# A change to a kernel

A Trainium2 kernel in raw Bass. Each change is traced through the code before it is run; then its result is given, and at the end why.

## The inputs

From the reference program:

~~~python
kernel_name = 'mk_vit_tower_d1_tok_img768_r4_ecd18a'
~~~

The reference program's inputs, by name, type and shape:

~~~text
x: float32 [2, 32, 128, 128]
L0_tok_conv_w: float32 [128, 32, 8, 8]
L0_tok_conv_b: float32 [128]
L0_tok_ln1_g: float32 [2, 128]
L0_tok_ln1_b: float32 [2, 128]
L0_tok_qkv_w: float32 [2, 128, 1536]
L0_tok_out_w: float32 [2, 512, 128]
L0_tok_out_b: float32 [2, 128]
L0_tok_ln2_g: float32 [2, 128]
L0_tok_ln2_b: float32 [2, 128]
L0_tok_ff1_w: float32 [2, 128, 512]
L0_tok_ff1_b: float32 [2, 512]
L0_tok_ff2_w: float32 [2, 512, 128]
L0_tok_ff2_b: float32 [2, 128]
L0_tok_lnf_g: float32 [128]
L0_tok_lnf_b: float32 [128]
L0_tok_head_w: float32 [128, 192]
L0_tok_head_b: float32 [192]
L0_attn_W_qkv: float32 [192, 576]
L0_attn_W_out: float32 [192, 192]
L0_attn_b_out: float32 [192]
L0_ffn_w_fc: float32 [768, 192]
L0_ffn_b_fc: float32 [768]
L0_ffn_w_proj: float32 [192, 768]
L0_ffn_b_proj: float32 [192]
L0_ffn_alpha_e: float32 [3]
L0_ffn_alpha_r: float32 [3]
~~~

## The kernel

This version passes the check below. Parts that the changes do not touch are left out, as marked.

~~~python
from contextlib import ExitStack
import numpy as np
import concourse.bass as bass
from concourse import mybir
F32 = mybir.dt.float32
F32R = mybir.dt.float32r
ALU = mybir.AluOpType
ACT = mybir.ActivationFunctionType
AX_X = mybir.AxisListType.X
P = 128
IMAGES, LAYERS = 2, 2
CHANNELS, SIDE, PATCH = 32, 128, 8
TOKENS = (SIDE // PATCH) ** 2
TILES = TOKENS // P
D = 128
KCONV = CHANNELS * PATCH * PATCH // P
HEADS, DH = 8, 64
INNER = HEADS * DH
PAIRS = INNER // P
FF = 512
FC = FF // P
E = 192
EC = 96
ECH = E // EC
EA, EB = 128, 64
HG = 6
KVW = EC + HG
H3, D3 = 12, 16
HMAX = 768
HC = HMAX // P
EMBED, RATIO = (96, 144, 192), (2, 3, 4)
MIX = len(EMBED) * len(RATIO)
SEG = 48
HSEG, ESEG = HMAX // SEG, E // SEG
EPS_LN, EPS_Z = 1e-5, 1e-6
STEPS = IMAGES * LAYERS
COL = {}
for _name, _n in (("conv_b", 1), ("ln1_g", LAYERS), ("ln1_b", LAYERS), ("ln2_g", LAYERS), ("ln2_b", LAYERS),
                  ("ff1_b", LAYERS * FC), ("lnf_g", 1), ("lnf_b", 1), ("b_fc", HC)):
    COL[_name] = (sum(n for _, n in COL.values()), _n)
NCOL = sum(n for _, n in COL.values())
ROW, _at = {}, 0
for _name, _n in (("out_b", LAYERS * D), ("ff2_b", LAYERS * D), ("head_b", E), ("b_out", E), ("b_proj", E)):
    ROW[_name] = _at
# ... lines 45 to 51 stand in the diff
    with ExitStack() as ctx:
        def sb(name, shape, dt=F32):
            return ctx.enter_context(nc.sbuf_tensor(name, shape, dt))
        def sem(name):
            return ctx.enter_context(nc.semaphore(name))
        def per_image(name, shape, dt=F32):
            return [sb(f"{name}{i}", shape, dt) for i in range(IMAGES)]
        def parts(name, shape):
            return sb(f"{name}_hi", shape, F32R), sb(f"{name}_lo", shape, F32R)
        small_sb = sb("small_sb", [P, P + KVW + NCOL])
        ident = small_sb[:, 0:P]
        headmask = small_sb[0:EC, P:P + KVW]
# ... lines 64 to 70 stand in the diff
        qkvw = [sb(f"qkvw{l}", [P, 3 * INNER]) for l in range(LAYERS)]
        qkw_parts = [parts(f"qkw{l}", [P, 2 * INNER]) for l in range(LAYERS)]
        ff1w_parts = [parts(f"ff1w{l}", [P, FF]) for l in range(LAYERS)]
        aqkvw = sb("aqkvw", [P, ECH, 3 * E])
        fcw = sb("fcw", [P, ECH, HMAX])
        aqkvw_parts = parts("aqkvw", [P, ECH, 3 * E])
        fcw_parts = parts("fcw", [P, ECH, HMAX])
        restw = [sb(f"restw{l}", [P, PAIRS * D + FF + FC * D]) for l in range(LAYERS)]
        rows_sb = sb("rows_sb", [P, NROW])
        mix_sb = sb("mix_sb", [MIX, HMAX + E + EB + HSEG + ESEG + 2])
        mix_at = np.cumsum([0, HMAX, E + EB, HSEG, ESEG, 1, 1])
        mask_h, mask_e, mask_hseg, mask_eseg, alpha_e, alpha_r = (
            mix_sb[:, int(a):int(b)] for a, b in zip(mix_at[:-1], mix_at[1:]))
        projw = sb("projw", [P, HC, E])
        headw = sb("headw", [P, E])
        aoutw = sb("aoutw", [EC, ECH, E])
        ones = sb("ones", [P, E])
        minus_half = sb("minus_half", [P, TILES])
        alpha = sb("alpha", [MIX, P])
        alpha_mask_e = sb("alpha_mask_e", [MIX, E + EB])
        alpha_eseg = sb("alpha_eseg", [MIX, ESEG + 1])
        fc_mix = sb("fc_mix", [P, ECH, HSEG])
        proj_mix = sb("proj_mix", [P, HC, ESEG + 1])
        fcb = sb("fcb", [P, HC])
        projb = sb("projb", [P, E])
        head_row = sb("head_row", [P, E])
        def outw(l, p):
            return restw[l][:, p * D:(p + 1) * D]
        def ff1w(l):
            return restw[l][:, PAIRS * D:PAIRS * D + FF]
        def ff2w(l, c):
            at = PAIRS * D + FF + c * D
            return restw[l][:, at:at + D]
        def bias_row(name, n=0, width=D):
            at = ROW[name] + n * width
            return rows_sb[:, at:at + width]
        x = per_image("x", [P, TILES, D])
        xb = per_image("xb", [P, TILES, D])
# ... lines 109 to 126 left out
        kexp = sb("kexp", [P, PAIRS, TOKENS])
        ktok = sb("ktok", [P, TILES, INNER])
        q = sb("q", [P, TILES, INNER])
        qn = sb("qn", [P, TILES, INNER])
        qT = sb("qT", [P, TILES, INNER])
        ykey = sb("ykey", [P, INNER])
        ctxbd = sb("ctxbd", [P, PAIRS, P])
        cw = sb("cw", [P, PAIRS, D])
        hid = sb("hid", [P, FC, TOKENS])
        spare = embed_sb[:].rearrange("p c n -> p (c n)")
# ... lines 137 to 144 left out
        hid3 = [patches1_sb[:, HC * i:HC * (i + 1), :] for i in range(IMAGES)]
        v3 = per_image("v3", [P, TILES, ECH, KVW])
        kv3 = per_image("kv3", [EC, ECH, KVW])
        den3 = per_image("den3", [P, TILES, H3])
        z3 = per_image("z3", [P, TILES, H3])
        qT3 = [patches1_sb[0:EC, IMAGES * HC + ECH * i:IMAGES * HC + ECH * (i + 1), :] for i in range(IMAGES)]
        attT3 = [qkvw[0][0:EC, i * ECH * TOKENS:(i + 1) * ECH * TOKENS].rearrange("p (c t) -> p c t", c=ECH)
                 for i in range(IMAGES)]
        outs_at = att_at + IMAGES * TILES * E
        outs = [spare[:, outs_at + i * TILES * E:outs_at + (i + 1) * TILES * E].rearrange("p (t n) -> p t n", t=TILES)
                for i in range(IMAGES)]
        bank = [ctx.enter_context(nc.psum_tensor(f"bank{i}", [P, 512], F32)) for i in range(8)]
        HROW_BANK = bank[6]
        CONV_BANK = [(bank[1], bank[5]), (bank[3], bank[6])]
        MIX_BANK = [bank[7], bank[0]]
        TURN1_BANK = [bank[4], bank[2], bank[3], bank[2]]
        TURN2_BANK = [bank[4], bank[6], bank[7], bank[4]]
        Q_BANK = [(bank[7], bank[1]), (bank[4], bank[3]), (bank[5], bank[1]), (bank[6], bank[2])]
        K_BANK = [(bank[5], bank[4]), (bank[6], bank[1]), (bank[3], bank[0]), (bank[3], bank[5])]
        KT_BANK = [(bank[2], bank[1]), (bank[0], bank[6]), (bank[4], bank[7]), (bank[5], bank[1])]
        QT_BANK = [(bank[5], bank[7]), (bank[0], bank[5]), (bank[3], bank[0]), (bank[7], bank[0])]
        ATT_BANK = [(bank[4], bank[3]), (bank[3], bank[7]), (bank[2], bank[2]), (bank[5], bank[2])]
        FF1_BANK = [(bank[4], bank[7]), (bank[0], bank[5]), (bank[4], bank[2]), (bank[5], bank[3])]
        FF2_BANK = [(bank[3], bank[0]), (bank[6], bank[4]), (bank[0], bank[7]), (bank[5], bank[4])]
        YK_BANK = [bank[4], bank[1], bank[4], bank[4]]
        CTX_BANK = [bank[7], bank[2], bank[0], bank[6]]
        CW_BANK = [bank[2], bank[6], bank[3], bank[3]]
        TURNF_BANK = [bank[6], bank[4]]
        HEAD_BANK = [bank[2], bank[7]]
        TURN3_BANK = [bank[2], bank[0]]
        TURN3_REST_BANK = [bank[7], bank[6]]
        TURN4_BANK = [bank[3], bank[5]]
        TURN4_REST_BANK = [bank[4], bank[1]]
        V3_BANK = [bank[3], bank[0]]
        CTX3_BANK = [bank[1], bank[6]]
        Q3_BANK = [bank[6], bank[3]]
        NUM3_BANK = [bank[1], bank[6]]
        AT3_BANK = [bank[5], bank[1]]
        ATT3_BANK = [bank[2], bank[7]]
        QK3_BANK = [(bank[5], bank[1]), (bank[3], bank[7])]
# ... lines 185 to 193 stand in the diff
            sem(n) for n in ("centred3", "centred_last", "coefficients_ready", "context3_done", "context3_ready", "context_block_ready_act",))
        context_block_ready_dve, context_done, context_out_done, context_scaled_ready, conv_done, denominator3_ready = (
            sem(n) for n in ("context_block_ready_dve", "context_done", "context_out_done", "context_scaled_ready", "conv_done", "denominator3_ready",))
        deviation1_ready, deviation2_ready, deviation3_ready, deviation4_ready, deviation_last_ready, fc3_done = (
            sem(n) for n in ("deviation1_ready", "deviation2_ready", "deviation3_ready", "deviation4_ready", "deviation_last_ready", "fc3_done",))
        ff1_done, ff1_weight_low, ff2_done, ff_in_high, ff_in_low, ff_in_ready = (
            sem(n) for n in ("ff1_done", "ff1_weight_low", "ff2_done", "ff_in_high", "ff_in_low", "ff_in_ready",))
        gelu3_ready, gelu_ready, h_and_proj_bias, h_mid, h_ready, head_done = (
            sem(n) for n in ("gelu3_ready", "gelu_ready", "h_and_proj_bias", "h_mid", "h_ready", "head_done",))
        head_in_ready, high3, high4, inverse3_ready, k_done, k_exp_ready = (
            sem(n) for n in ("head_in_ready", "high3", "high4", "inverse3_ready", "k_done", "k_exp_ready",))
        k_inverse_ready, k_max_ready, k_tokens_act, k_tokens_dve, k_turned, key_weight_high = (
            sem(n) for n in ("k_inverse_ready", "k_max_ready", "k_tokens_act", "k_tokens_dve", "k_turned", "key_weight_high",))
        key_weight_low0, keys_of_y_done, keys_of_y_ready_act, keys_of_y_ready_dve, last_turned, low3 = (
            sem(n) for n in ("key_weight_low0", "keys_of_y_done", "keys_of_y_ready_act", "keys_of_y_ready_dve", "last_turned", "low3",))
        low4, mean1_ready, mean2_ready, mean3_ready, mean4_ready, mean_last_ready = (
            sem(n) for n in ("low4", "mean1_ready", "mean2_ready", "mean3_ready", "mean4_ready", "mean_last_ready",))
        moments1_done, moments2_done, moments3_done, moments4_done, moments_done, moments_last_done = (
            sem(n) for n in ("moments1_done", "moments2_done", "moments3_done", "moments4_done", "moments_done", "moments_last_done",))
        normalised2, normalised4, numerators3_done, out3_done, out_ready, phi3_exp_ready = (
            sem(n) for n in ("normalised2", "normalised4", "numerators3_done", "out3_done", "out_ready", "phi3_exp_ready",))
        phi3_plus_one_ready, phi3_ready, proj3_done, proj_masks_ready, q3_columns, q3_turned = (
            sem(n) for n in ("phi3_plus_one_ready", "phi3_ready", "proj3_done", "proj_masks_ready", "q3_columns", "q3_turned",))
        q_columns_act, q_done, q_exp_ready, q_inverse_ready, q_max_ready, q_normalised = (
            sem(n) for n in ("q_columns_act", "q_done", "q_exp_ready", "q_inverse_ready", "q_max_ready", "q_normalised",))
        q_shifted, q_sum_ready, q_turned, qk3_done, query_weight_high, rest_high3 = (
            sem(n) for n in ("q_shifted", "q_sum_ready", "q_turned", "qk3_done", "query_weight_high", "rest_high3",))
        rest_high4, turned3, turned4, v3_done, v3_ready, x_and_ff2_bias = (
            sem(n) for n in ("rest_high4", "turned3", "turned4", "v3_done", "v3_ready", "x_and_ff2_bias",))
        x_mid, x_new, x_ready, xn_turned, y_high, y_low = (
            sem(n) for n in ("x_mid", "x_new", "x_ready", "xn_turned", "y_high", "y_low",))
        y_ready, y_turned = (
            sem(n) for n in ("y_ready", "y_turned",))
        consts_set = sem("consts_set")
        stored = sem("stored")
        block = ctx.enter_context(nc.Block())
        @block.sync
# ... lines 231 to 266 stand in the diff
            sp.wait_ge(out_ready, 3)
            store(1, 0)
            sp.wait_ge(out_ready, 4)
            store(1, 1)
            sp.wait_ge(stored, 16 * TILES * IMAGES)
        @block.tensor
        def _(pe):
            def warm_up(dst, n):
                for _ in range(n):
                    mm = nc.tensor.matmul(dst[:, 0:E], ones[:, 0:P], ones[:], start=True, stop=True)
                return mm
            def conv(i, first, last):
                for c in range(first, last):
                    for t in range(TILES):
# ... lines 281 to 290 stand in the diff
                return mm
            def turn3(dst, dst_rest, src):
                for t in range(TILES):
                    nc.tensor.transpose(dst[:, t * P:(t + 1) * P], src[:, t, 0:EA], ident)
                    mm = nc.tensor.transpose(dst_rest[0:EB, t * P:(t + 1) * P], src[:, t, EA:E], ident)
                return mm
            def q_high(s, t):
                l, i = divmod(s, IMAGES)
                for part in range(2):
                    mm = nc.tensor.matmul(Q_BANK[s][t][:], yT_hi[i][:, t * P:(t + 1) * P],
                                          qkw_parts[l][part][:, 0:INNER], start=(part == 0), stop=False)
                return mm
            def q_low(s, t):
                l, i = divmod(s, IMAGES)
                return nc.tensor.matmul(Q_BANK[s][t][:], yT_lo[i][:, t * P:(t + 1) * P],
                                        qkw_parts[l][0][:, 0:INNER], start=False, stop=True)
            def k_high(s, c):
                l, i = divmod(s, IMAGES)
                for part in range(2):
                    mm = nc.tensor.matmul(K_BANK[s][c // 2][:, (c % 2) * TOKENS:(c % 2 + 1) * TOKENS],
                                          qkw_parts[l][part][:, INNER + c * P:INNER + (c + 1) * P], yT_hi[i][:],
                                          start=(part == 0), stop=False)
                return mm
            def k_low(s, c):
                l, i = divmod(s, IMAGES)
                return nc.tensor.matmul(K_BANK[s][c // 2][:, (c % 2) * TOKENS:(c % 2 + 1) * TOKENS],
                                        qkw_parts[l][0][:, INNER + c * P:INNER + (c + 1) * P], yT_lo[i][:],
                                        start=False, stop=True)
            def turn_k(s, t, half):
                for c in (2 * half, 2 * half + 1):
                    mm = nc.tensor.transpose(KT_BANK[s][t][:, c * P:(c + 1) * P], kexp[:, c, t * P:(t + 1) * P], ident)
                return mm
            def turn_q(s, t):
                for c in range(PAIRS):
                    mm = nc.tensor.transpose(QT_BANK[s][t][:, c * P:(c + 1) * P], qn[:, t, c * P:(c + 1) * P], ident)
                return mm
            def keys_of_y(s, t):
                return nc.tensor.matmul(YK_BANK[s][:], y[s % IMAGES][:, t, :], ktok[:, t, :],
                                        start=(t == 0), stop=(t == TILES - 1))
            def context(s, half):
                for p in (2 * half, 2 * half + 1):
                    at = 2 * INNER + p * P
                    mm = nc.tensor.matmul(CTX_BANK[s][:, p * P:(p + 1) * P], qkvw[s // IMAGES][:, at:at + P],
                                          ykey[:, p * P:(p + 1) * P], start=True, stop=True)
                return mm
            def context_out(s):
                for p in range(PAIRS):
                    mm = nc.tensor.matmul(CW_BANK[s][:, p * D:(p + 1) * D], ctxbd[:, p, :], outw(s // IMAGES, p),
                                          start=True, stop=True)
                return mm
            def attend(s, t, half):
                for c in (2 * half, 2 * half + 1):
                    mm = nc.tensor.matmul(ATT_BANK[s][t][:, 0:D], qT[:, t, c * P:(c + 1) * P], cw[:, c, :],
                                          start=(c == 0), stop=(c == PAIRS - 1))
                return mm
            def ff1_high(s, c):
                l, i = divmod(s, IMAGES)
                for part in range(2):
                    mm = nc.tensor.matmul(FF1_BANK[s][c // 2][:, (c % 2) * TOKENS:(c % 2 + 1) * TOKENS],
                                          ff1w_parts[l][part][:, c * P:(c + 1) * P], yT_hi[i][:],
                                          start=(part == 0), stop=False)
                return mm
# ... lines 353 to 356 left out
            def ff2(s, c):
                for t in range(TILES):
                    mm = nc.tensor.matmul(FF2_BANK[s][t][:, 0:D], hid[:, c, t * P:(t + 1) * P],
                                          ff2w(s // IMAGES, c), start=(c == 0), stop=(c == FC - 1))
                return mm
# ... lines 362 to 366 left out
            def mix_proj_masks():
                for c in range(HC):
                    at = c * (ESEG + 1)
                    mm = nc.tensor.matmul(MIX_BANK[1][:, at:at + ESEG + 1], mask_h[:, c * P:(c + 1) * P],
                                          alpha_eseg[:], start=True, stop=True)
                return mm
            def head_offset():
                return nc.tensor.matmul(HROW_BANK[:, 0:E], lnf_b_wide, headw[:], start=True, stop=True)
            def head(i, t):
                return nc.tensor.matmul(HEAD_BANK[i][:, t * E:(t + 1) * E], yT[i][:, t * P:(t + 1) * P], headw[:],
                                        start=True, stop=True)
            def rows192(dst, i, t, at, stages):
                tile = slice(t * P, (t + 1) * P)
                if "high" in stages:
                    nc.tensor.matmul(dst, yT3_hi[i][:, tile], aqkvw_parts[0][:, 0, at], start=True, stop=False)
                    mm = nc.tensor.matmul(dst, yT3_hi[i][:, tile], aqkvw_parts[1][:, 0, at], start=False, stop=False)
                if "low" in stages:
                    nc.tensor.matmul(dst, yT3_lo[i][:, tile], aqkvw_parts[0][:, 0, at], start=False, stop=False)
                    nc.tensor.matmul(dst, yT3_rest[i][:, tile], aqkvw_parts[0][:, 1, at], start=False, stop=False)
                    mm = nc.tensor.matmul(dst, yT3_rest[i][:, tile], aqkvw_parts[1][:, 1, at], start=False, stop=True)
                return mm
            def qk3_high(i, t):
                return rows192(QK3_BANK[i][t][:, 0:2 * E], i, t, slice(0, 2 * E), ("high",))
            def qk3_low(i, t):
                return rows192(QK3_BANK[i][t][:, 0:2 * E], i, t, slice(0, 2 * E), ("low",))
            def v3_rows(i, t):
                return rows192(V3_BANK[i][:, t * E:(t + 1) * E], i, t, slice(2 * E, 3 * E), ("high", "low"))
            def context3(i):
                for c in range(ECH):
                    for t in range(TILES):
                        mm = nc.tensor.matmul(CTX3_BANK[i][0:EC, c * KVW:(c + 1) * KVW],
                                              qk3[i][:, t, E + c * EC:E + (c + 1) * EC], v3[i][:, t, c, :],
                                              start=(t == 0), stop=(t == TILES - 1))
                return mm
            def turn_heads(dst, src):
                for t in range(TILES):
                    for c in range(ECH):
                        at = c * TOKENS + t * P
                        mm = nc.tensor.transpose(dst[0:EC, at:at + P], src[:, t, c * EC:(c + 1) * EC], ident)
                return mm
            def numerators3(i):
                for t in range(TILES):
                    for c in range(ECH):
                        at = (t * ECH + c) * KVW
                        mm = nc.tensor.matmul(NUM3_BANK[i][:, at:at + KVW], qT3[i][:, c, t * P:(t + 1) * P],
                                              kv3[i][:, c, :], start=True, stop=True)
                return mm
            def attend3(i, t):
                for c in range(ECH):
                    mm = nc.tensor.matmul(ATT3_BANK[i][:, t * E:(t + 1) * E], attT3[i][:, c, t * P:(t + 1) * P],
                                          aoutw[:, c, :], start=(c == 0), stop=(c == ECH - 1))
                return mm
            def fc3(i, c):
                at = slice(c * P, (c + 1) * P)
                dst = FC3_BANK[i][c // 2][:, (c % 2) * TOKENS:(c % 2 + 1) * TOKENS]
                nc.tensor.matmul(dst, fcw_parts[0][:, 0, at], yT3_hi[i][:], start=True, stop=False)
                nc.tensor.matmul(dst, fcw_parts[1][:, 0, at], yT3_hi[i][:], start=False, stop=False)
                nc.tensor.matmul(dst, fcw_parts[0][:, 0, at], yT3_lo[i][:], start=False, stop=False)
                nc.tensor.matmul(dst, fcw_parts[0][:, 1, at], yT3_rest[i][:], start=False, stop=False)
                return nc.tensor.matmul(dst, fcw_parts[1][:, 1, at], yT3_rest[i][:], start=False, stop=True)
            def proj3(i, c, t):
                return nc.tensor.matmul(PROJ3_BANK[i][t][:, 0:E], hid3[i][:, c, t * P:(t + 1) * P], projw[:, c, :],
# ... lines 429 to 468 stand in the diff
            pe.wait_ge(y_low, 1)
            k_low(0, 0).then_inc(k_done, 1)
            pe.wait_ge(consts_set, 15)
            q_high(0, 0)
            k_high(0, 1)
            q_low(0, 0).then_inc(q_done, 1)
            k_high(0, 2)
            k_low(0, 1).then_inc(k_done, 1)
            q_high(0, 1)
            q_low(0, 1).then_inc(q_done, 1)
# ... lines 479 to 497 stand in the diff
            pe.wait_ge(q_normalised, 1)
            turn_q(0, 0).then_inc(q_turned, 1)
            pe.wait_ge(k_tokens_dve, 1)
            keys_of_y(0, 0).then_inc(keys_of_y_done, 1)
            pe.wait_ge(k_tokens_act, 1)
            keys_of_y(0, 1).then_inc(keys_of_y_done, 1)
            pe.wait_ge(y_ready, 4)
            turn(TURN1_BANK[1], y[1]).then_inc(y_turned, 1)
            mix_proj_masks()
            pe.wait_ge(y_high, 2)
            k_high(1, 0)
            pe.wait_ge(keys_of_y_ready_dve, 1)
            pe.wait_ge(loaded["v0"], 16)
            context(0, 0).then_inc(context_done, 1)
            pe.wait_ge(y_low, 2)
            k_low(1, 0).then_inc(k_done, 1)
            k_high(1, 1)
            k_high(1, 2)
            k_low(1, 1).then_inc(k_done, 1)
            k_low(1, 2).then_inc(k_done, 1)
            pe.wait_ge(keys_of_y_ready_act, 1)
            context(0, 1).then_inc(context_done, 1)
            k_high(1, 3)
            k_low(1, 3).then_inc(k_done, 1)
            q_high(1, 0)
            q_low(1, 0).then_inc(q_done, 1)
            q_high(1, 1)
            q_low(1, 1).then_inc(q_done, 1)
            pe.wait_ge(context_block_ready_act, 1)
            pe.wait_ge(context_block_ready_dve, 1)
            pe.wait_ge(loaded["rest0"], 16)
            context_out(0).then_inc(context_out_done, 1)
            pe.wait_ge(q_normalised, 2)
            turn_q(0, 1).then_inc(q_turned, 1)
            pe.wait_ge(proj_masks_ready, 1)
            turn_k(1, 0, 0).then_inc(k_turned, 1)
            pe.wait_ge(k_exp_ready, 8)
            turn_k(1, 0, 1).then_inc(k_turned, 1)
# ... lines 536 to 690 left out
            pe.wait_ge(loaded["head"], 16)
# ... lines 692 to 736 left out
            head(0, 0).then_inc(head_done, 1)
            head(0, 1).then_inc(head_done, 1)
# ... lines 739 to 757 left out
            head(1, 0).then_inc(head_done, 1)
            head(1, 1).then_inc(head_done, 1)
# ... lines 760 to 779 left out
            pe.wait_ge(loaded["aout"], 16)
# ... lines 781 to 852 left out
        def _(dve):
# ... lines 854 to 873 left out
            def widen_offset():
                return nc.vector.tensor_scalar(lnf_b_wide, ones[:, 0:P], col("lnf_b"), None, ALU.mult)
# ... lines 876 to 883 left out
            def qk_low_part(l, half):
                at = slice(half * INNER, (half + 1) * INNER)
                return low_part(qkw_parts[l][1][:, at], qkvw[l][:, at], qkw_parts[l][0][:, at])
# ... lines 887 to 917 left out
            def mixing_coefficients():
                nc.vector.tensor_scalar(alpha[:], ones[0:MIX, 0:P], alpha_e, alpha_r, ALU.mult, ALU.mult)
                nc.vector.tensor_scalar(alpha_mask_e[:], mask_e, alpha_e, alpha_r, ALU.mult, ALU.mult)
                nc.vector.tensor_scalar(alpha_eseg[:, 0:ESEG], mask_eseg, alpha_e, alpha_r, ALU.mult, ALU.mult)
                return nc.vector.tensor_scalar(alpha_eseg[:, ESEG:], ones[0:MIX, 0:1], alpha_e, alpha_r, ALU.mult,
# ... lines 923 to 950 left out
                                               num3(i)[:, :, EC:KVW], EPS_Z, None, ALU.add)
            def inverse3(i):
                return nc.vector.reciprocal(z3[i][:], den3[i][:])
            def attention3(i, t):
                return nc.vector.tensor_tensor(
                    att3[i][:, t, :].rearrange("p (c h d) -> p c h d", c=ECH, d=D3),
                    num3(i)[:, ECH * t:ECH * (t + 1), 0:EC].rearrange("p c (h d) -> p c h d", d=D3),
                    z3[i][:, t, :].rearrange("p (c h) -> p c h", c=ECH).unsqueeze(3).to_broadcast([P, ECH, HG, D3]),
                    ALU.mult)
            def add_attention3(i, t):
                return nc.vector.tensor_tensor(h[i][:, t, :], ATT3_BANK[i][:, t * E:(t + 1) * E], hb[i][:, t, :],
                                               ALU.add)
            def add_ff3(i, t):
                return nc.vector.tensor_tensor(outs[i][:, t, :], PROJ3_BANK[i][t][:, 0:E], hb[i][:, t, :], ALU.add)
            nc.vector.memset(ones[:], 1.0).then_inc(consts_set, 1)
            nc.vector.memset(minus_half[:], -0.5).then_inc(consts_set, 1)
            for i in range(IMAGES):
                nc.vector.memset(stats[i][:, :, 6:8], 0.0).then_inc(consts_set, 1)
                nc.vector.memset(stats[i][:, :, 8:9], D * EPS_LN).then_inc(consts_set, 1)
                nc.vector.memset(stats3[i][:, :, 6:8], 0.0).then_inc(consts_set, 1)
                nc.vector.memset(stats3[i][:, :, 8:9], E * EPS_LN).then_inc(consts_set, 1)
                nc.vector.memset(v3[i][:, :, :, EC:KVW], 1.0).then_inc(consts_set, 1)
            nc.vector.memset(ctxbd[:], 0.0).then_inc(consts_set, 1)
            nc.vector.memset(aqkvw_parts[1][EB:P, 1, :].bitcast(F32), 0.0).then_inc(consts_set, 1)
            nc.vector.memset(fcw_parts[1][EB:P, 1, :].bitcast(F32), 0.0).then_inc(consts_set, 1)
            dve.wait_ge(conv_done, 1)
            moments(0, 0, CONV_BANK[0][0][:, 0:D]).then_inc(moments_done, 1)
            dve.wait_ge(consts_set, 15)
            dve.wait_ge(moments_done, 1)
            mean_and_variance(0, 0, stats).then_inc(mean1_ready, 1)
            dve.wait_ge(conv_done, 2)
            moments(0, 1, CONV_BANK[0][1][:, 0:D]).then_inc(moments_done, 1)
            dve.wait_ge(mean1_ready, 1)
            dve.wait_ge(x_ready, 1)
            dve.wait_ge(loaded["rg"], 16)
            centre_and_gain(0, 0).then_inc(centred1, 1)
            dve.wait_ge(moments_done, 2)
            mean_and_variance(0, 1, stats).then_inc(mean1_ready, 1)
# ... lines 989 to 1000 stand in the diff
            low_part(yT_lo[0][:], TURN1_BANK[0][:, 0:TOKENS], yT_hi[0][:]).then_inc(y_low, 1)
            dve.wait_ge(k_done, 2)
            k_max(0, 0).then_inc(k_max_ready, 1)
            q_max(0, 0).then_inc(q_max_ready, 1)
            dve.wait_ge(k_done, 4)
            k_max(0, 1).then_inc(k_max_ready, 1)
            q_max(0, 1).then_inc(q_max_ready, 1)
            dve.wait_ge(q_max_ready, 1)
            q_shift(0, 0).then_inc(q_shifted, 1)
            dve.wait_ge(consts_set, 1)
            dve.wait_ge(loaded["mix"], 16)
            mixing_coefficients().then_inc(coefficients_ready, 1)
            dve.wait_ge(q_max_ready, 2)
            q_shift(0, 1).then_inc(q_shifted, 1)
            dve.wait_ge(q_exp_ready, 1)
            q_sum(0, 0).then_inc(q_sum_ready, 1)
            dve.wait_ge(q_sum_ready, 1)
            q_inverse_sum(0, 0).then_inc(q_inverse_ready, 1)
            dve.wait_ge(conv_done, 3)
            moments(1, 0, CONV_BANK[1][0][:, 0:D]).then_inc(moments_done, 1)
            dve.wait_ge(k_turned, 2)
            evict(ktok[:, 0, :], KT_BANK[0][0][:]).then_inc(k_tokens_dve, 1)
            dve.wait_ge(moments_done, 3)
            mean_and_variance(1, 0, stats).then_inc(mean1_ready, 1)
            dve.wait_ge(mean1_ready, 3)
            dve.wait_ge(x_ready, 3)
            centre_and_gain(1, 0).then_inc(centred1, 1)
            dve.wait_ge(conv_done, 4)
            moments(1, 1, CONV_BANK[1][1][:, 0:D]).then_inc(moments_done, 1)
            widen_offset()
            dve.wait_ge(moments_done, 4)
            mean_and_variance(1, 1, stats).then_inc(mean1_ready, 1)
            dve.wait_ge(x_ready, 4)
            dve.wait_ge(mean1_ready, 4)
            centre_and_gain(1, 1).then_inc(centred1, 1)
            dve.wait_ge(deviation1_ready, 2)
            scale_and_offset(1, 0).then_inc(y_ready, 1)
            dve.wait_ge(centred1, 4)
# ... lines 1039 to 1396 left out
        def _(act):
# ... lines 1398 to 1427 left out
            def phi3_plus_one(i, t):
                return nc.scalar.activation(qk3p[i][:, t, :], QK3_BANK[i][t][:, 0:2 * E], ACT.Identity,
                                            bias=ones[:, 0:1], scale=rstd[i][:, t:t + 1])
# ... lines 1431 to 1438 left out
            evict(x[0][:, 0, :], CONV_BANK[0][0][:, 0:D]).then_inc(x_ready, 1)
            act.wait_ge(moments_done, 2)
            evict(x[0][:, 1, :], CONV_BANK[0][1][:, 0:D]).then_inc(x_ready, 1)
            act.wait_ge(loaded["qkv0k"], 16)
            evict(qkw_parts[0][0][:, INNER:2 * INNER], qkvw[0][:, INNER:2 * INNER]).then_inc(key_weight_high, 1)
            act.wait_ge(loaded["qkv0q"], 16)
            evict(qkw_parts[0][0][:, 0:INNER], qkvw[0][:, 0:INNER]).then_inc(query_weight_high, 1)
            act.wait_ge(y_turned, 1)
            evict(yT_hi[0][:], TURN1_BANK[0][:, 0:TOKENS]).then_inc(y_high, 1)
            act.wait_ge(loaded["aqkv"], 16)
# ... lines 1449 to 1459 left out
            evict(x[1][:, 0, :], CONV_BANK[1][0][:, 0:D]).then_inc(x_ready, 1)
# ... lines 1461 to 1465 left out
            evict(x[1][:, 1, :], CONV_BANK[1][1][:, 0:D]).then_inc(x_ready, 1)
# ... lines 1467 to 1470 left out
            act.wait_ge(loaded["qkv1"], 16)
            evict(qkw_parts[1][0][:, INNER:2 * INNER], qkvw[1][:, INNER:2 * INNER]).then_inc(key_weight_high, 1)
            evict(qkw_parts[1][0][:, 0:INNER], qkvw[1][:, 0:INNER]).then_inc(query_weight_high, 1)
# ... lines 1474 to 1498 left out
            act.wait_ge(loaded["rest1"], 16)
# ... lines 1500 to 1579 left out
            evict(fcw_parts[0][:, 0, :], fcw[:, 0, :])
            evict(fcw_parts[0][:, 1, :], fcw[:, 1, :])
# ... lines 1582 to 1653 left out
        def _(pool):
# ... lines 1655 to 1658 left out
            def qk_low_part(l, half):
                at = slice(half * INNER, (half + 1) * INNER)
                return low_part(qkw_parts[l][1][:, at], qkvw[l][:, at], qkw_parts[l][0][:, at])
# ... lines 1662 to 1675 left out
            def mix_fc(c):
                view = fcw[:, c, :].rearrange("p (s n) -> p s n", n=SEG)
                return nc.gpsimd.tensor_tensor(view, view, fc_mix[:, c, :].unsqueeze(2).to_broadcast([P, HSEG, SEG]),
                                               ALU.mult)
            def mix_proj():
                for c in range(HC):
                    view = projw[:, c, :].rearrange("p (s n) -> p s n", n=SEG)
                    last = nc.gpsimd.tensor_tensor(view, view,
                                                   proj_mix[:, c, 0:ESEG].unsqueeze(2).to_broadcast([P, ESEG, SEG]),
                                                   ALU.mult)
                return last
# ... lines 1687 to 1695 left out
            pool.wait_ge(loaded["rows"], 32)
# ... lines 1697 to 1700 left out
            qk_low_part(1, 0)
            qk_low_part(1, 1)
            low_part(aqkvw_parts[1][:, 0, :], aqkvw[:, 0, :], aqkvw_parts[0][:, 0, :])
            pool.wait_ge(loaded["fc"], 16)
# ... lines 1705 to 1727 left out
            pool.wait_ge(loaded["proj"], 16)
# ... lines 1729 to 1752 left out
            add_row(1, bias_row("ff2_b", 1)).then_inc(x_and_ff2_bias, 1)
            low_part(fcw_parts[1][0:EB, 1, :], fcw[0:EB, 1, :], fcw_parts[0][0:EB, 1, :])
            pool.wait_ge(mean3_ready, 2)
            inverse_deviation(0).then_inc(deviation3_ready, 1)
            add_row3(0, bias_row("b_out", 0, E))
            pool.wait_ge(mean_last_ready, 4)
            inverse_deviation(1).then_inc(deviation_last_ready, 1)
            pool.wait_ge(mean3_ready, 4)
            inverse_deviation(1).then_inc(deviation3_ready, 1)
            low_part(fcw_parts[1][:, 0, :], fcw[:, 0, :], fcw_parts[0][:, 0, :])
            add_row3(1, bias_row("b_out", 0, E))
            pool.wait_ge(mean4_ready, 2)
            inverse_deviation(0).then_inc(deviation4_ready, 1)
            pool.wait_ge(mean4_ready, 4)
            inverse_deviation(1).then_inc(deviation4_ready, 1)
            add_row3(0, projb[:]).then_inc(h_and_proj_bias, 1)
            add_row3(1, projb[:]).then_inc(h_and_proj_bias, 1)
def _chunks(w, rows):
    return np.ascontiguousarray(w.reshape(w.shape[0] // rows, rows, w.shape[1]).transpose(1, 0, 2))
def _rows192(w):
    return np.stack([w[0:EA], np.concatenate([w[EA:E], w[EA:E]])], axis=1)
def kernel(**inputs):
    import concourse.bacc as bacc
    from concourse.bass_utils import run_bass_kernel_spmd
    a = {k: np.asarray(v) for k, v in inputs.items()}
    T = "L0_tok_"
    g = SIDE // PATCH
    xt = a["x"].reshape(IMAGES, CHANNELS, g, PATCH, g, PATCH).transpose(0, 1, 3, 5, 2, 4)
    xt = xt.reshape(IMAGES, KCONV * P, TOKENS)
    convT = a[T + "conv_w"].reshape(D, KCONV * P).T
    embed0 = _chunks(np.concatenate([convT, xt[0]], axis=1), P)
    patches1 = _chunks(xt[1], P)
    cols = [a[T + "conv_b"][None]]
    cols += [a[T + n] for n in ("ln1_g", "ln1_b", "ln2_g", "ln2_b")]
    cols += [a[T + "ff1_b"].reshape(LAYERS * FC, P), a[T + "lnf_g"][None], a[T + "lnf_b"][None],
             a["L0_ffn_b_fc"].reshape(HC, P)]
    headmask = np.zeros((P, KVW), np.float32)
    headmask[:EC, :EC] = np.kron(np.eye(HG, dtype=np.float32), np.ones((D3, D3), np.float32))
# ... lines 1791 to 1798 stand in the diff
                            _chunks(a[T + "ff2_w"][l], P).reshape(P, -1)], axis=1) for l in range(LAYERS)]
    mask_h = np.array([[u < r * e for u in range(HMAX)] for e in EMBED for r in RATIO], np.float32)
    mask_e = np.array([[u < e for u in range(E)] for e in EMBED for r in RATIO], np.float32)
    alpha_e = np.repeat(a["L0_ffn_alpha_e"], len(RATIO))[:, None]
    alpha_r = np.tile(a["L0_ffn_alpha_r"], len(EMBED))[:, None]
    host = {
        "small": small, "convb": convb, "norm_rows0": norm_rows[0], "norm_rows1": norm_rows[1], "embed0": embed0, "patches1": patches1,
        "qkv_w": a[T + "qkv_w"], "rest_w": np.stack(rest), "rows": rows,
        "mix": np.concatenate([mask_h, mask_e, mask_e[:, EA:], mask_h[:, ::SEG], mask_e[:, ::SEG], alpha_e, alpha_r], axis=1),
        "fc_w": _rows192(a["L0_ffn_w_fc"].T), "proj_w": _chunks(a["L0_ffn_w_proj"].T, P),
        "head_w": a[T + "head_w"], "aqkv_w": _rows192(a["L0_attn_W_qkv"]),
        "aout_w": _chunks(a["L0_attn_W_out"], EC),
    }
    host = {k: np.ascontiguousarray(v) for k, v in host.items()}
    nc = bacc.Bacc("TRN2", target_bir_lowering=False, num_devices=1)
    args = {k: nc.dram_tensor(f"in_{k}", v.shape, F32, kind="ExternalInput").ap() for k, v in host.items()}
    out = nc.dram_tensor("out_tokens", (IMAGES, P, TILES, E), F32, kind="ExternalOutput").ap()
    build(nc, out=out, **args)
    r = run_bass_kernel_spmd(nc, [{f"in_{k}": v for k, v in host.items()}], core_ids=[0])
    got = r.results[0]["out_tokens"]
    return np.ascontiguousarray(got.transpose(0, 2, 1, 3)).reshape(IMAGES, TOKENS, E)
~~~

## The check

Each version is built for the chip and then run in the instruction-level simulator with its race detector on. The run must end, and the outputs must be finite and agree with the reference within bounds. A version can fail by a data race, a semaphore race, a deadlock, NaN or inf, wrong values, a read of memory that it has not written, or a refusal by the build. The simulator fills memory that was never written with NaN and refuses most reads of bytes that still belong to an earlier tile.

## Change 1, to the kernel above

~~~diff
--- before.py
+++ after.py
@@ -45,7 +45,8 @@
     _at += _n
 NROW = _at
 GROW = 2 * D
-CONV_AT = (0, 1, 4, 8, 12, KCONV)
+CONV_AT = (0, 1, 2, 4, 6, 8, 10, 12, 14, 15, KCONV)
+PATCH_AT = (0, 4, 8, KCONV)
 CONV_PIECES = len(CONV_AT) - 1
 def build(nc, small, convb, norm_rows0, norm_rows1, embed0, patches1, qkv_w, rest_w, rows, mix, fc_w, proj_w,
           head_w, aqkv_w, aout_w, out):
@@ -64,7 +65,7 @@
         def col(name, n=0):
             at = P + KVW + COL[name][0] + n
             return small_sb[:, at:at + 1]
-        convb_sb = sb("convb_sb", [P, D])
+        convb_sb = sb("convb_sb", [1, D])
         norm_rows_sb = [sb(f"norm_rows_sb{l}", [P, GROW]) for l in range(LAYERS)]
         embed_sb = sb("embed_sb", [P, KCONV, D + TOKENS])
         patches1_sb = sb("patches1_sb", [P, KCONV, TOKENS])
@@ -185,9 +186,10 @@
         PROJ3_BANK = [(bank[0], bank[3]), (bank[4], bank[5])]
         FC3_BANK = [(bank[3], bank[2], bank[6]), (bank[5], bank[0], bank[0])]
         loaded = {n: sem(f"loaded_{n}") for n in (
-            "aout", "aqkv", "cb", "embed0", "embed1", "embed2", "embed3", "embed4", "fc", "head",
-            "mix", "patches1a", "patches1b", "proj", "qkv0k", "qkv0q", "qkv1", "rest0", "rest1",
+            "aout", "aqkv", "cb", "fc", "head", "mix", "proj", "qkv0k", "qkv0q", "qkv1", "rest0", "rest1",
             "rg", "rows", "small", "v0")}
+        loaded_embed = [sem(f"loaded_embed{n}") for n in range(CONV_PIECES)]
+        loaded_patches = [sem(f"loaded_patches{n}") for n in range(len(PATCH_AT) - 1)]
         aqkv_weight_high, attention3_columns, attention3_ready, attention3_turned, attention_done, centred1 = (
             sem(n) for n in ("aqkv_weight_high", "attention3_columns", "attention3_ready", "attention3_turned", "attention_done", "centred1",))
         centred3, centred_last, coefficients_ready, context3_done, context3_ready, context_block_ready_act = (
@@ -231,36 +233,37 @@
         def _(sp):
             def load(dst, src, name):
                 sp.dma_start(dst, src).then_inc(loaded[name], 16)
-            def load_embed(first, last, name):
-                load(embed_sb[:, first:last, :], embed0[:, first:last, :], name)
-            def load_patches(first, last, name):
-                load(patches1_sb[:, first:last, :], patches1[:, first:last, :], name)
+            def load_embed(n):
+                at = slice(CONV_AT[n], CONV_AT[n + 1])
+                sp.dma_start(embed_sb[:, at, :], embed0[:, at, :]).then_inc(loaded_embed[n], 16)
+            def load_patches(n):
+                at = slice(PATCH_AT[n], PATCH_AT[n + 1])
+                sp.dma_start(patches1_sb[:, at, :], patches1[:, at, :]).then_inc(loaded_patches[n], 16)
             def store(i, t):
                 sp.dma_start(out[i, :, t, :], outs[i][:, t, :]).then_inc(stored, 16)
-            load_embed(0, 1, "embed0")
-            load_embed(1, 4, "embed1")
-            load_embed(4, 8, "embed2")
+            load_embed(0)
             load(convb_sb[:], convb, "cb")
-            load_embed(8, 12, "embed3")
-            load_embed(12, 16, "embed4")
-            load_patches(0, 8, "patches1a")
+            for n in range(1, CONV_PIECES):
+                load_embed(n)
+            load(qkvw[0][:, INNER:2 * INNER], qkv_w[0][:, INNER:2 * INNER], "qkv0k")
             load(norm_rows_sb[0][:], norm_rows0.to_broadcast([P, GROW]), "rg")
-            load(qkvw[0][:, INNER:2 * INNER], qkv_w[0][:, INNER:2 * INNER], "qkv0k")
             load(small_sb[:], small, "small")
+            load_patches(0)
             load(qkvw[0][:, 0:INNER], qkv_w[0][:, 0:INNER], "qkv0q")
+            load_patches(1)
+            load_patches(2)
             load(headw[:], head_w, "head")
             load(aqkvw[:], aqkv_w, "aqkv")
-            load_patches(8, 16, "patches1b")
+            load(mix_sb[:], mix, "mix")
             load(norm_rows_sb[1][:], norm_rows1.to_broadcast([P, GROW]), "rows")
             load(rows_sb[:], rows.to_broadcast([P, NROW]), "rows")
-            load(mix_sb[:], mix, "mix")
             load(qkvw[0][:, 2 * INNER:], qkv_w[0][:, 2 * INNER:], "v0")
+            load(restw[0][:], rest_w[0], "rest0")
+            load(qkvw[1][:], qkv_w[1], "qkv1")
+            load(restw[1][:], rest_w[1], "rest1")
+            load(fcw[:], fc_w, "fc")
+            load(projw[:], proj_w, "proj")
             load(aoutw[:], aout_w, "aout")
-            load(restw[1][:], rest_w[1], "rest1")
-            load(qkvw[1][:], qkv_w[1], "qkv1")
-            load(projw[:], proj_w, "proj")
-            load(fcw[:], fc_w, "fc")
-            load(restw[0][:], rest_w[0], "rest0")
             sp.wait_ge(out_ready, 2)
             store(0, 1)
             store(0, 0)
@@ -281,10 +284,12 @@
                         left = (embed_sb[:, c, D + t * P:D + (t + 1) * P] if i == 0
                                 else patches1_sb[:, c, t * P:(t + 1) * P])
                         mm = nc.tensor.matmul(CONV_BANK[i][t][:, 0:D], left, embed_sb[:, c, 0:D],
-                                              start=(c == 0), stop=False)
-                return mm
-            def conv_bias(i, t):
-                return nc.tensor.matmul(CONV_BANK[i][t][:, 0:D], ones[:, 0:P], convb_sb[:], start=False, stop=True)
+                                              start=(c == 0), stop=(c == KCONV - 1))
+                        if c == KCONV - 1:
+                            mm.then_inc(conv_done, 1)
+            def conv_bias(i):
+                for t in range(TILES):
+                    nc.tensor.matmul(CONV_BANK[i][t][:, 0:D], ones[0:1, 0:P], convb_sb[:], start=False, stop=False)
             def turn(dst, src):
                 for t in range(TILES):
                     mm = nc.tensor.transpose(dst[:, t * P:(t + 1) * P], src[:, t, 0:D], ident)
@@ -429,40 +434,21 @@
                                         start=(c == 0), stop=(c == HC - 1))
             pe.wait_ge(consts_set, 1)
             warm_up(bank[0], 4)
-            pe.wait_ge(loaded["embed0"], 16)
+            pe.wait_ge(loaded_embed[0], 16)
             conv(0, 0, 1)
-            warm_up(bank[0], 2)
-            pe.wait_ge(loaded["embed1"], 16)
-            conv(0, 1, 2)
-            conv(0, 2, 3)
-            conv(0, 3, 4)
-            warm_up(bank[0], 2)
-            pe.wait_ge(loaded["embed2"], 16)
-            conv(0, 4, 5)
-            conv(0, 5, 6)
-            conv(0, 6, 7)
-            conv(0, 7, 8)
-            pe.wait_ge(loaded["embed3"], 16)
-            conv(0, 8, 9)
-            conv(0, 9, 10)
-            conv(0, 10, 11)
-            conv(0, 11, 12)
-            pe.wait_ge(loaded["embed4"], 16)
-            conv(0, 12, 13)
-            conv(0, 13, 14)
-            conv(0, 14, 15)
-            conv(0, 15, 16)
             pe.wait_ge(loaded["cb"], 16)
-            conv_bias(0, 0).then_inc(conv_done, 1)
-            conv_bias(0, 1).then_inc(conv_done, 1)
-            pe.wait_ge(loaded["patches1a"], 16)
-            conv(1, 0, 2)
-            conv(1, 2, 4)
-            conv(1, 4, 6)
+            conv_bias(0)
+            for n in range(1, CONV_PIECES):
+                pe.wait_ge(loaded_embed[n], 16)
+                conv(0, CONV_AT[n], CONV_AT[n + 1])
+            pe.wait_ge(loaded_patches[0], 16)
+            conv(1, 0, 1)
+            conv_bias(1)
+            conv(1, 1, 3)
             pe.wait_ge(y_ready, 2)
             pe.wait_ge(loaded["small"], 16)
             turn(TURN1_BANK[0], y[0]).then_inc(y_turned, 1)
-            conv(1, 6, 8)
+            conv(1, 3, 4)
             pe.wait_ge(y_high, 1)
             pe.wait_ge(key_weight_low0, 1)
             k_high(0, 0)
@@ -479,19 +465,17 @@
             k_low(0, 2).then_inc(k_done, 1)
             k_high(0, 3)
             k_low(0, 3).then_inc(k_done, 1)
-            pe.wait_ge(loaded["patches1b"], 16)
-            conv(1, 8, 10)
-            conv(1, 10, 12)
+            pe.wait_ge(loaded_patches[1], 16)
+            conv(1, 4, 8)
             pe.wait_ge(k_exp_ready, 2)
             turn_k(0, 0, 0).then_inc(k_turned, 1)
-            conv(1, 12, 14)
-            conv(1, 14, 16)
-            conv_bias(1, 0).then_inc(conv_done, 1)
+            pe.wait_ge(loaded_patches[2], 16)
+            conv(1, 8, 12)
             pe.wait_ge(k_exp_ready, 4)
             turn_k(0, 0, 1).then_inc(k_turned, 1)
+            conv(1, 12, KCONV)
             pe.wait_ge(coefficients_ready, 1)
             mix_fc_masks()
-            conv_bias(1, 1).then_inc(conv_done, 1)
             pe.wait_ge(q_shifted, 2)
             turn_k(0, 1, 0).then_inc(k_turned, 1)
             turn_k(0, 1, 1).then_inc(k_turned, 1)
@@ -989,12 +973,12 @@
             dve.wait_ge(mean1_ready, 2)
             dve.wait_ge(x_ready, 2)
             centre_and_gain(0, 1).then_inc(centred1, 1)
+            dve.wait_ge(key_weight_high, 1)
+            qk_low_part(0, 1).then_inc(key_weight_low0, 1)
             dve.wait_ge(deviation1_ready, 1)
             scale_and_offset(0, 0).then_inc(y_ready, 1)
             dve.wait_ge(centred1, 2)
             scale_and_offset(0, 1).then_inc(y_ready, 1)
-            dve.wait_ge(key_weight_high, 1)
-            qk_low_part(0, 1).then_inc(key_weight_low0, 1)
             dve.wait_ge(query_weight_high, 1)
             qk_low_part(0, 0)
             dve.wait_ge(y_high, 1)
@@ -1791,8 +1775,7 @@
     headmask[:EC, EC:] = np.kron(np.eye(HG, dtype=np.float32), np.ones((D3, 1), np.float32))
     small = np.concatenate([np.eye(P, dtype=np.float32), headmask, np.concatenate(cols).T], axis=1)
     norm_rows = [np.concatenate([a[T + "ln1_g"][l], a[T + "ln1_b"][l]])[None] for l in range(LAYERS)]
-    convb = np.zeros((P, D), np.float32)
-    convb[0] = a[T + "conv_b"]
+    convb = a[T + "conv_b"][None]
     rows = np.concatenate([a[T + "out_b"].reshape(-1), a[T + "ff2_b"].reshape(-1), a[T + "head_b"],
                            a["L0_attn_b_out"], a["L0_ffn_b_proj"]])[None]
     rest = [np.concatenate([_chunks(a[T + "out_w"][l], P).reshape(P, -1), a[T + "ff1_w"][l],
~~~

### Trace

1. Inventory of the diff.
 - `CONV_AT` becomes eleven bounds, and `PATCH_AT = (0, 4, 8, KCONV)` is new.
 - `convb_sb` changes from `[P, D]` to `[1, D]`.
 - The `loaded` dict loses its embed and patches names. `loaded_embed` and `loaded_patches` are new semaphore lists.
 - SP: loaders by piece number, and a new order of the loads.
 - PE helpers: `conv` closes its group at c = 15 and increments `conv_done`. `conv_bias(i)` becomes a one-row accumulating matmul without an increment.
 - PE stream, image 0: bias after chunk 0, then a loop. Image 1: chunks split 1, 2, 1, 4, 4, 4, with its bias after chunk 0. Banks 1, 5, 3, 6.
 - PE stream, middle: `mix_fc_masks()` now follows the last `conv_done` increment.
 - DVE: `qk_low_part(0, 1)` moves ahead of both `scale_and_offset` calls.
 - Host: `convb` becomes one row.

2. Piece bounds. `KCONV` = 32·64/128 = 16. `CONV_AT` gives 0-1, 1-2, 2-4, 4-6, 6-8, 8-10, 10-12, 12-14, 14-15, 15-16, which is ten pieces and covers all 16 chunks. `CONV_PIECES` = 10. `PATCH_AT` gives 0-4, 4-8, 8-16. SP issues `load_embed(0)`, then n = 1..9, and patches 0, 1, 2. Each semaphore takes one DMA of 16. PE waits 16 on each before it reads: piece 0 first, piece 4 before chunks 6-7, piece 9 before chunk 15. Image 1 reads chunks 0-3 after patches 0, 4-7 after patches 1, and 8-15 after patches 2. Its weights come from `embed_sb`, fully waited for by then. Closed.

3. Semaphore count. The dict keeps 16 names, with 10 and 3 added: 29. The named groups are 17·6 + 2 = 104, plus `consts_set` and `stored`: 135. The Trainium skill gives 256 per core. What the builder reserves is not shown, but the growth is 6.

4. One-row bias. Is the operand legal, and is the value right? lhsT is `ones[0:1, 0:P]` and rhs is `convb_sb[:]` of `[1, D]`, both starting at partition 0 with contraction 1. The result is 1·b[n] on all 128 output rows. Before, 127 rows of zeros were added to the same product. The host array is `a[T + "conv_b"][None]`, shape (1, 128), and the DMA has equal shapes. PE waits `loaded["cb"]` before `conv_bias(0)`, and that also covers image 1. `ones` is ordered by `consts_set >= 1`. SBUF does not grow. Closed.

5. Accumulation flags. Image 0, c = 0: t = 0 starts bank 1 and t = 1 starts bank 5. The bias adds with start=False in both, where the bits are set. c = 1 adds, a middle trip c = 8 adds, and c = 15 stops with an increment. Image 1 uses banks 3 and 6. Does another group start there while they are open? Printed writes between them: `TURN1_BANK[0]` is bank 4, `K_BANK[0]` banks 5 and 4, `Q_BANK[0]` banks 7 and 1, and `KT_BANK[0][0]` bank 2. None is 3 or 6. Each bank gets bias once. Closed.

6. Is `conv_done` still ordered? c = 15, t = 0 raises it to 1 and t = 1 to 2; `conv(1, 12, KCONV)` raises it to 3, then 4. All are matmuls of one engine, which complete in program order. DVE waits 1, 2, 3, 4 for the matching bank. At value 1 DVE reads bank 1 while PE writes bank 5; at 3, bank 3 while PE writes bank 6. No collision.

7. Deadlock question. Previously `conv_done` 3 came before `pe.wait_ge(k_exp_ready, 4)`; now it comes after. DVE before `dve.wait_ge(conv_done, 3)` issues both `k_max`, both `q_max`, both `q_shift` and the coefficients, and waits `q_exp_ready >= 1`. Its own path needs only K and Q of step 0, which PE issues before the `k_exp_ready` waits. ACT must produce four k exponentials before it blocks on the moments of image 1. The lines between `act.wait_ge(loaded["aqkv"], 16)` and `evict(x[1][:, 0, :], ...)` are left out. The first q exponential must be there or earlier, because DVE needs it before it can reach `moments(1, 0, ...)`, which ACT's eviction follows. No printed line shows a cycle, though the position of the third and fourth k exponentials is not printed.

8. `conv_done` 4 needs `k_exp_ready` 4 and patches 2, no longer `coefficients_ready`. DVE issues the coefficients before its wait for 3, so nothing closes a loop there. `turn_k(0, 1, ...)` needs `q_shifted` 2, also before that wait.

9. A moved order: `mix_fc_masks()` carries no increment. Formerly `conv_bias(1, 1).then_inc(conv_done, 1)` followed it, so `conv_done >= 4` implied that the masks were in `MIX_BANK[0]` = bank 7. Now 4 does not imply it; the next increment covering it is `k_turned` 3, from `turn_k(0, 1, 0)`. Does a reader rely on `conv_done` 4, directly or through `moments_done` 4? On DVE the lines after that wait, `widen_offset()`, `mean_and_variance`, `centre_and_gain` and `scale_and_offset`, touch no bank 7. The eviction into `fc_mix` is left out. A reader after `k_turned` 4 or `keys_of_y_done` would be safe. Open on unseen lines.

10. Does bank 7 get written by the masks while its Q data are still read? `Q_BANK[0][0]` is bank 7. `coefficients_ready` is incremented by DVE after `q_shift(0, 0)`, and that wait still precedes the masks. The shift may not be the last Q reader if ACT reads the bank, but this order is unchanged in the diff.

11. Reuse of banks 1 and 5 by Q and K. PE waits `y_ready >= 2` before `k_high(0, 0)`. That follows `centred1` 2, after `x_ready` 2 and the moments. Closed.

12. DVE move. `qk_low_part(0, 1)` waits `key_weight_high >= 1`. ACT gives it after `moments_done >= 2` and `loaded["qkv0k"]`; both moments precede it on DVE, and `x_ready` 2 is already passed. ACT waits `y_turned` only afterwards, so the later `y_ready` makes no cycle. The low part reads the rounded half after the wait and writes a separate buffer; PE waits `key_weight_low0`. Closed.

13. Load order. Loads carry no waits, so reordering cannot block SP. `"rows"` still receives two increments of 16, and Pool waits 32. `mix`, `rest0`, `qkv1`, `fc`, `proj` and `aout` keep their own semaphores and destinations. Printed waits stand under those names: `mix`, `rest0`, `qkv1`, `fc`, `proj` and `aout`, and also under `v0`. `widen_offset` reads `small_sb` after `conv_done` 4, and PE waits `small` before `conv(1, 12, KCONV)`, so the order still holds.

14. Weighing. Bounds, flags, counts, the bias operand and DMA waits hold. The riskiest new access is the unprinted read of the masks in bank 7: if it leans on `conv_done` 4 it would race. The line that covers it otherwise is `turn_k(0, 1, 0).then_inc(k_turned, 1)`. Next is the unprinted ACT order of step 7. No printed line shows a fault, so a pass is forecast with that reservation.

Verdict before the run: it passes the check (chance of passing: 72 in 100).

### Result

The version passed the check.

## Why change 1 passed

A near version deadlocked:

~~~text
DeadlockException: Deadlock detected!
simulate(): machine quiescent with 30 timeline(s) still parked — deadlock:
  core 0 I-1271: parked on SemWait { wait: SyncWait { sync_type: semaphore, id: 193, ant_name: Some("moments_done"), wait_mode: sem_ge_imm, wait_value: Some(2), wait_reg: None }, receive_overhead_ns: 8 }
  core 0 I-1488: parked on SemWait { wait: SyncWait { sync_type: semaphore, id: 184, ant_name: Some("mean1_ready"), wait_mode: sem_ge_imm, wait_value: Some(2), wait_reg: None }, receive_overhead_ns: 35 }
[cut]
~~~

From that version to this one:

~~~diff
--- before.py
+++ after.py
@@ -286,6 +286,6 @@
                         mm = nc.tensor.matmul(CONV_BANK[i][t][:, 0:D], left, embed_sb[:, c, 0:D],
                                               start=(c == 0), stop=(c == KCONV - 1))
-                    if c == KCONV - 1:
-                        mm.then_inc(conv_done, 1)
+                        if c == KCONV - 1:
+                            mm.then_inc(conv_done, 1)
             def conv_bias(i):
                 for t in range(TILES):
~~~

The place most easily broken is the count of `conv_done`. The diff drops the four `.then_inc(conv_done, 1)` on the old `conv_bias(i, t)` and puts `if c == KCONV - 1: mm.then_inc(conv_done, 1)` inside the `t` loop. With `TILES` = 2 the last chunk then gives two increments per image: 1 and 2 for banks 1 and 5, 3 and 4 for banks 3 and 6. DVE waits for exactly these values before each `moments`.

In the near version the same two lines stand one level out, after the `t` loop. Only the matmul of t = 1 increments, so image 0 brings `conv_done` to 1. DVE passes `dve.wait_ge(conv_done, 1)` and then stops at `dve.wait_ge(conv_done, 2)`. `moments(0, 1, ...)` never issues and `moments_done` stays at 1. The message shows a wait on `moments_done` for 2 and one on `mean1_ready` for 2, both downstream of it. PE stops likewise at `pe.wait_ge(y_ready, 2)`, before the last chunks of image 1, so no later increment can help. The cut message does not print the `conv_done` wait itself; the code fixes it.

The deciding rule comes from the code: a wait for n needs increments that can be reached and that add up to at least n; where each adds 1, as on `conv_done`, that is n increments.

The trace in hindsight. The forecast was right. Step 6 decided it: "c = 15, t = 0 raises it to 1 and t = 1 to 2", and every wait from 1 to 4 meets its own bank. Recounted: ten embed pieces, three patch pieces and 29 load semaphores agree, as do 17·6 + 2 = 104 named ones plus two, 135 in all.

Steps 7, 9 and 10 rested on left-out lines: the ACT exponentials, the eviction into `fc_mix`, and the last reader of Q in bank 7. The pass settles for the simulator that steps 7 and 9 hide no deadlock or race; nothing about the chip follows.

To carry over. When increments move from separate calls into a loop, count the increments per trip at the exact indentation and compare the total with every wait value on that semaphore.
